# A change to a kernel

A Trainium2 kernel in raw Bass. Each change is traced through the code before it is run; then its result is given, and at the end why.

## The inputs

From the reference program:

~~~python
kernel_name = 'mk_decoder_postln_d1_seqx_r8_cc8c5e'
~~~

The reference program's inputs, by name, type and shape:

~~~text
x: float32 [32, 64, 256]
ctx_2048: float32 [32, 64, 256]
L0_attn_w_project: float32 [768, 256]
L0_attn_w_out: float32 [256, 256]
L0_xattn_Wq: float32 [64, 64]
L0_xattn_bq: float32 [64]
L0_xattn_Wk: float32 [64, 64]
L0_xattn_bk: float32 [64]
L0_xattn_Wv: float32 [64, 64]
L0_xattn_bv: float32 [64]
L0_xattn_Wo: float32 [64, 64]
L0_xattn_bo: float32 [64]
L0_ffn_w1: float32 [1024, 256]
L0_ffn_b1: float32 [1024]
L0_ffn_ln_g: float32 [1024]
L0_ffn_ln_b: float32 [1024]
L0_ffn_w2: float32 [256, 1024]
L0_ffn_b2: float32 [256]
~~~

## The kernel

This version passes the check below. Parts that the changes do not touch are left out, as marked.

~~~python
import itertools
from contextlib import ExitStack
import numpy as np
import concourse.bass as bass
from concourse import mybir
ALU = mybir.AluOpType
ACT = mybir.ActivationFunctionType
AXL = mybir.AxisListType
F32 = mybir.dt.float32
BF16 = mybir.dt.bfloat16
F16 = mybir.dt.float16
P = 128
D = 256
NPAIR = 16
SEQ = 64
SH, SD = 16, 16
XH, XC = 8, 8
INNER = 1024
EPS = 1e-5
MASK = -4.0e9
ROUND = 12582912.0
ROUND16, OFF16 = ROUND + 0x6600, 1536.0
PART_SLOT = {"q": (0, 1, 2), "k": (1, 2, 0)}
HALF, HH = 64, XH // 2
# ... lines 25 to 31 left out
class Pair:
    def __init__(self, turn, off):
        self.turn, self.off = turn, off
# ... lines 35 to 37 left out
        self.ring, self.rounds = off % 3, off // 3
        self.slot, self.laps = off % 4, off // 4
    def plus(self, n):
        return Pair(self.turn, self.off + n)
class Event:
    def __init__(self, sem, steps):
        self.sem, self.steps = sem, steps
    def at(self, pair, step):
        return self.steps * pair.v + step
def build_layer(nc, x, xT, ctx, wpT, woT, xW, xB, rows, w1T, w2T, attn_tables, rotary_tables, out):
    with ExitStack() as outer:
        es = outer
        def sb(name, shape, dt=F32):
            return es.enter_context(nc.sbuf_tensor(name, shape, dt))
        def bank(name, dt=F32):
            return es.enter_context(nc.psum_tensor(name, [P, 2048 // (4 if dt == F32 else 2)], dt))
        def sem(name):
            return es.enter_context(nc.semaphore(name))
# ... lines 56 to 71 left out
        w1f, w2f = sb("w1f", [P, 2 * INNER]), sb("w2f", [P, 8 * D])
        w1q, w2q = sb("w1q", [P, 2, INNER], BF16), sb("w2q", [P, 8, D], BF16)
        row_tab = sb("row_tab", [P, SEQ + D + 3 * INNER])
        bvr, b2r = row_tab[:, 0:SEQ], row_tab[:, SEQ:SEQ + D]
# ... lines 76 to 82 stand in the diff
        halves = sb("halves", [P, NPAIR])
        rnd, rnd16, nrnd16 = sb("rnd", [P, 1]), sb("rnd16", [P, 1]), sb("nrnd16", [P, 1])
        identh = sb("identh", [P, P], F16)
# ... lines 86 to 91 left out
        g_b = [bank(f"g_b{n}") for n in range(2)]
# ... lines 93 to 98 left out
        GROUPS = (slice(0, NPAIR - 2), slice(NPAIR - 2, NPAIR - 1), slice(NPAIR - 1, NPAIR))
        phase_a = outer.enter_context(ExitStack())
        es = phase_a
        X = sb("X", [P, 2, D])
# ... lines 103 to 148 left out
        parts_hbm = {n: [nc.dram_tensor(f"parts_{n}{p}", (4, P, D), BF16, kind="Internal").ap() for p in range(2)] for n in "qk"}
        mrow = [[sem(f"mrow{p}{b}") for b in range(2)] for p in range(3)]
        mx_ps, mx_red = event("mx_ps", 16), event("mx_red", 16)
# ... lines 152 to 158 stand in the diff
        def wait(eng, ev, pair, step):
            eng.wait_ge(ev.sem, ev.at(pair, step))
        def carry_wait():
            nc.vector.tensor_copy(unused[:], half[:])
        def real(pair):
            return 0 <= pair.v < NPAIR
        def fresh(pair):
            return real(pair) and pair.v > 2
        def has(pair, back):
            return not isinstance(pair.v, int) or pair.v >= back
# ... lines 169 to 185 left out
        def at_copy(act, i, g):
# ... lines 187 to 189 left out
            nc.scalar.activation(AT[:, :], g_b[g][:, 0:D], ACT.Identity, bias=xb["v"]).then_inc(at_sb.sem, 1)
        def square_sum(act, i):
# ... lines 192 to 194 left out
            nc.scalar.activation(sqs[:].unsqueeze(1), XALL[:, bass.ds(i.v, 1), :], ACT.Square,
                                 accum_out=sumsq[:, bass.ds(i.v, 1)]).then_inc(s_sq, 1)
        def u_norm(dve, i, b, g):
# ... lines 198 to 207 left out
            nc.vector.tensor_tensor(AN[:, :, b, :].rearrange("p u (h c) -> p u h c", c=XC), sums[:, :, :, 0:XC],
                                    RD[:].rearrange("p (u h) -> p u h", u=2).unsqueeze(3).broadcast_to([P, 2, XH, XC]),
                                    ALU.mult).then_inc(u_nrm.sem, 1)
        def norm2_stats(dve, i, g):
# ... lines 212 to 215 left out
            nc.vector.scalar_tensor_tensor(out=Y2[:].unsqueeze(1), in0=g_b[g][:, 0:D].unsqueeze(1), scalar=xb["o"],
                                           in1=XALL[:, bass.ds(i.v, 1), :], op0=ALU.add, op1=ALU.add).then_inc(ln2.sem, 1)
            wait(dve, ln2, i, 1)
            nc.vector.bn_stats(st2[:], Y2[:]).then_inc(ln2.sem, 1)
            wait(dve, ln2, i, 2)
            nc.vector.bn_aggr(mv2[:], st2[:]).then_inc(ln2.sem, 1)
        def norm2(act, i):
            wait(act, ln2, i, 6)
            nc.scalar.activation(XALL[:, i.v, :], Y2[:], ACT.Identity, bias=rs2[:, 2:3], scale=rs2[:, 1:2]).then_inc(ln2.sem, 1)
        def norm2_max(dve, i):
            wait(dve, ln2, i, 7)
            nc.vector.tensor_reduce(amax[:, bass.ds(i.v, 1)], XALL[:, bass.ds(i.v, 1), :], AXL.X, ALU.max,
                                    apply_absolute_value=True).then_inc(s_amax, 1)
        def rstd(pool, ev, i, mv, rs):
            wait(pool, ev, i, 3)
            nc.gpsimd.tensor_tensor(rs[:, 0:1], mv[:, 1:2], epsc[:], ALU.add).then_inc(ev.sem, 1)
            wait(pool, ev, i, 4)
            nc.gpsimd.tensor_tensor(rs[:, 1:2], rs[:, 0:1], half[:], ALU.pow).then_inc(ev.sem, 1)
            wait(pool, ev, i, 5)
            nc.gpsimd.tensor_scalar(rs[:, 2:3], mv[:, 0:1], rs[:, 1:2], -1.0, ALU.mult, ALU.mult).then_inc(ev.sem, 1)
        def mean_square(dve, n):
            c = GROUPS[n]
            dve.wait_ge(s_sq, c.stop)
            nc.vector.tensor_scalar(sumsq[:, c], sumsq[:, c], 1.0 / D, EPS, ALU.mult, ALU.add).then_inc(s_pow, 1)
        def mean_power(pool, n):
            c = GROUPS[n]
            pool.wait_ge(s_pow, 2 * n + 1)
            nc.gpsimd.tensor_tensor(rms[:, c], sumsq[:, c], halves[:, c], ALU.pow).then_inc(s_pow, 1)
        def factors(dve, n):
            def link(ins, step):
                ins.then_inc(s_st, 1)
                dve.wait_ge(s_st, 5 * n + step)
# ... lines 248 to 259 left out
        def _(sp):
            def load_x(a):
                if has(a, 2):
                    wait(sp, ln1, a.plus(-2), 1)
                sp.dma_start(X[:, a.p, :], x[bass.ds(a.v, 1)].rearrange("o p d -> (o p) d")).then_inc(ld_x[a.p], 16)
# ... lines 265 to 274 left out
            def store_parts(n, j):
                if has(j, 2):
                    sp.wait_ge(expand[n][j.plus(-2).ring], NEXPAND * (j.plus(-2).rounds + 1))
                wait(sp, split[n], j, 5)
                dst = parts_hbm[n][j.p].rearrange("t r x -> r t x")
                for slots, parts in (((0, 2), (0, 2)), ((2, 4), (1, 3))) if n == "q" else (((0, 3), (0, 3)), ((3, 4), (1, 2))):
                    sp.dma_start(dst[:, slice(*slots)], part[n][:, slice(*parts)]).then_inc(stored[n][j.p], 16)
            def expand_rows(n, j):
                if has(j, 3):
                    wait(sp, e_ps, j.plus(-3), 16)
                elif n == "k":
                    sp.wait_ge(s_pad[j.ring], 2)
# ... lines 287 to 336 left out
            def body(i):
# ... lines 338 to 356 left out
                if i.v == 0:
                    sp.dma_start(w1f[:].rearrange("p (k n) -> p k n", k=2), w1T.rearrange("(k p) n -> p k n", p=P)).then_inc(ld_ffn, 16)
                    sp.dma_start(w2f[:].rearrange("p (k n) -> p k n", k=8), w2T.rearrange("(k p) n -> p k n", p=P)).then_inc(ld_ffn, 16)
# ... lines 360 to 364 left out
        def _(pe):
            last_read = {}
            def use(bank, ev, pair, step):
                if bank.name in last_read:
                    pe.wait_ge(*last_read[bank.name])
                last_read[bank.name] = (ev.sem, ev.at(pair, step))
# ... lines 371 to 379 left out
            def v_proj(a, bank):
                pe.wait_ge(ld_xT[a.p], 16 * (a.uses + 1))
                ps = use(bank, vs_sb, a, 3)
                for k in range(2):
                    last = nc.tensor.matmul(ps[:, 0:D], XT[:, a.p, k, :], wp[:, k, 2 * D:3 * D], start=k == 0, stop=k == 1)
                last.then_inc(vs_ps.sem, 1)
# ... lines 386 to 409 left out
            def self_pv(a):
# ... lines 411 to 414 left out
                for j in range(8):
                    for b in range(2):
                        col = P * (j // 4) + SEQ * b
# ... lines 418 to 445 left out
            def max_ready(i, n):
                if n == 0:
                    pe.wait_ge(expand["q"][i.ring], NEXPAND * (i.rounds + 1))
                    pe.wait_ge(expand["k"][i.ring], NEXPAND * (i.rounds + 1))
                if has(i, 1) or n >= 2:
                    pe.wait_ge(mx_red.sem, 16 * i.v + n - 1)
            def max_head(i, n, k):
                b, u, q, low = n // 8, (n // 4) % 2, (n % 4) // 2, HALF * (1 - n % 2)
                h = 2 * q + k
                m = nc.tensor.matmul(mx_b[n % 2][:, D * k:D * k + D],
                                     QA[low:low + K_MAX, 2 * i.ring + b, h, P * u:P * u + P],
                                     KA[low:low + K_MAX, 2 * i.ring + b, h, :], start=True, stop=True)
# ... lines 458 to 468 left out
            def exp_ready(i, n):
                b = n // 8
                if n % 8 == 0:
                    pe.wait_ge(mrow[i.ring][b], NMROW * (i.rounds + 1))
                if has(i, 1) or n >= 2:
                    pe.wait_ge(e_sb.sem, 16 * i.v + n - 1)
            def exp_head(i, n, k):
                b, s4, sc, low = n // 8, (n // 4) % 2, (n // 2) % 2, HALF * (n % 2)
                h = 2 * s4 + k
                m = nc.tensor.matmul(e_b[n % 2][:, D * k:D * k + D],
                                     KA[low:low + K_EXP, 2 * i.ring + b, h, P * sc:P * sc + P],
                                     QA[low:low + K_EXP, 2 * i.ring + b, h, :], start=True, stop=True)
                if k == 1:
                    m.then_inc(e_ps.sem, 1)
            def pv_quad(i, m):
                b, s4, sc = m // 4, (m // 2) % 2, m % 2
                if m % 4 == 0:
                    wait(pe, xv_sb, i, 1)
                    if b == 1:
                        wait(pe, u_sb, i, 1)
                    elif has(i, 1):
                        wait(pe, u_sb, i.plus(-1), 2)
                wait(pe, e_sb, i, 2 * m + 2)
                for j in range(4):
                    last = nc.tensor.matmul(u_b[32 * j:32 * j + 32, D * s4:D * s4 + D],
# ... lines 494 to 504 stand in the diff
                for s in range(16):
                    ahead, n = tile_at(i, s + AHEAD)
# ... lines 507 to 510 left out
                        exp_ready(i, s)
                        exp_head(i, s, 0)
                    if real(ahead):
# ... lines 514 to 523 stand in the diff
                        rotary_proj("q", g_b[1], j)
                    if s == 3 and real(prev):
                        u_transpose(pe, prev, 1, use(g_b[2], u_nrm, prev, 4))
                    if s == 4 and fresh(a):
                        scores(a)
                    if s == 5 and real(prev):
# ... lines 530 to 555 stand in the diff
                pe.wait_ge(ld_wv, 16)
                v_proj(p0, mx_b[0])
                rotary_proj("k", e_b[0], p0)
# ... lines 559 to 566 left out
                v_proj(p1, mx_b[0])
# ... lines 568 to 574 left out
                v_proj(p2, e_b[0])
# ... lines 576 to 578 left out
            pv_quad(Pair(0, NPAIR - 1), 7)
        @block.scalar
        def _(act):
# ... lines 582 to 615 left out
            def mt_copy(i, b, g):
                wait(act, mt_ps, i, b + 1)
                before = i.plus(b - 1)
                if b == 1 or has(i, 1):
                    act.wait_ge(mrow[before.ring][1 - b], NMROW * (before.rounds + 1))
# ... lines 621 to 627 left out
            def u_copy(i, b):
                wait(act, pv, i, 4 * b + 4)
                if b == 1:
                    wait(act, ut_ps, i, 1)
                elif has(i, 1):
                    wait(act, ut_ps, i.plus(-1), 2)
                nc.scalar.activation(US[:].rearrange("p s t -> p (s t)"), u_b[:, :], ACT.Copy).then_inc(u_sb.sem, 1)
            def norm1(a):
                wait(act, ln1, a, 6)
                nc.scalar.activation(XALL[:, a.v, :], Y1[:], ACT.Identity, bias=rs1[:, 2:3], scale=rs1[:, 1:2]).then_inc(ln1.sem, 1)
            def xv_copy(v):
                wait(act, xv_ps, v, 1)
                if has(v, 2):
                    wait(act, pv, v.plus(-2), 8)
                act.wait_ge(s_ones, 1)
# ... lines 643 to 656 stand in the diff
            act.wait_ge(s_init, NINIT)
            nc.scalar.activation(warm[:], half[:], ACT.Exp)
            def prologue():
# ... lines 660 to 676 left out
                self_exp(p2, 0)
            def body(i):
                prev, nxt, j, a = i.plus(-1), i.plus(1), i.plus(2), i.plus(3)
# ... lines 680 to 691 stand in the diff
                        at_copy(act, prev, 2)
                    if s == 7 and real(nxt):
                        xv_copy(nxt)
# ... lines 695 to 701 stand in the diff
                    if s == 12 and real(a):
                        pt_copy(a)
                    if s == 13 and real(prev):
                        norm2(act, prev)
                    if s == 13 and real(a):
                        ao_copy(a)
                    if s == 15 and real(i.plus(4)):
# ... lines 709 to 718 stand in the diff
        def k_mask(eng, ops, a, c, ev):
            wait(eng, qk_sb, a, 1)
            if has(a, 1):
                wait(eng, sc_ps, a.plus(-1), 1)
            ops.tensor_tensor(KM[:, c], QK[:, 2 + c, :].unsqueeze(1).broadcast_to([P, 4, P]),
                      kmask.unsqueeze(2).broadcast_to([P, 4, P]), ALU.mult).then_inc(ev[c].sem, 1)
# ... lines 725 to 728 left out
        def self_norm(eng, ops, a):
            wait(eng, s_sum, a, 2)
            ops.tensor_tensor(SP[:], SP[:], srec[:].unsqueeze(2).broadcast_to([P, SH, SEQ]),
                              ALU.mult).then_inc(s_norm.sem, 1)
        def split_parts(eng, ops, n, j):
# ... lines 734 to 736 left out
            ops.tensor_tensor(full[n][:], a, b, ALU.add).then_inc(ev.sem, 1)
# ... lines 738 to 740 left out
            ops.tensor_tensor(part[n][:, s0, :], a, b, ALU.add).then_inc(ev.sem, 1)
            wait(eng, ev, j, 2)
            ops.tensor_tensor(part[n][:, s1, :], full[n][:], part[n][:, s0, :], ALU.subtract).then_inc(ev.sem, 1)
            wait(eng, ev, j, 3)
            ops.tensor_tensor(full[n][:], full[n][:], part[n][:, s0, :], ALU.subtract).then_inc(ev.sem, 1)
            wait(eng, ev, j, 4)
            ops.tensor_tensor(part[n][:, s2, :], full[n][:], part[n][:, s1, :], ALU.subtract).then_inc(ev.sem, 1)
        @block.vector
        def _(dve):
            def row_max(a, r):
                if r == 1:
                    wait(dve, sc_ps, a, 1)
                nc.vector.tensor_reduce(smax[:].rearrange("p (c r k) -> p c r k", c=2, r=2)[:, :, r],
                                        g_b[r][:, :].rearrange("p (c k s) -> p c k s", c=2, s=SEQ),
                                        AXL.X, ALU.max).then_inc(sc_sub.sem, 1)
            def minus_max(a, r):
# ... lines 757 to 759 left out
                nc.vector.tensor_tensor(SP[:].rearrange("p (c r k) s -> p c r k s", c=2, r=2)[:, :, r],
                                        g_b[r][:, :].rearrange("p (c k s) -> p c k s", c=2, s=SEQ),
                                        smax[:].rearrange("p (c r k) -> p c r k", c=2, r=2)[:, :, r].unsqueeze(3)
                                        .broadcast_to([P, 2, 4, SEQ]), ALU.subtract).then_inc(sc_sub.sem, 1)
            def self_sum(a):
# ... lines 765 to 767 left out
                nc.vector.tensor_reduce(ssum[:], SP[:], AXL.X, ALU.add).then_inc(s_sum.sem, 1)
                wait(dve, s_sum, a, 1)
                nc.vector.reciprocal(srec[:], ssum[:]).then_inc(s_sum.sem, 1)
            def norm1_stats(a):
# ... lines 772 to 775 left out
                nc.vector.tensor_tensor(Y1[:], g_b[1][:, 0:D], X[:, a.p, :], ALU.add).then_inc(ln1.sem, 1)
                wait(dve, ln1, a, 1)
                nc.vector.bn_stats(st1[:], Y1[:]).then_inc(ln1.sem, 1)
                wait(dve, ln1, a, 2)
                nc.vector.bn_aggr(mv1[:], st1[:]).then_inc(ln1.sem, 1)
            def rotate(n, bank, j):
# ... lines 782 to 784 left out
                for m, tab in ((0, cos), (1, sin)):
                    nc.vector.scalar_tensor_tensor(out=rot[n][:, m, :], in0=bank[:, D * m:D * m + D],
                                                   scalar=xb[n + "AB"[m]], in1=tab[:],
                                                   op0=ALU.add, op1=ALU.mult).then_inc(ro_sb[n].sem, 1)
            def max_tile(i, n):
# ... lines 790 to 793 left out
                nc.vector.tensor_reduce(MX[:, b, e, 2 * q:2 * q + 2, u],
                                        mx_b[n % 2][:, :].rearrange("p (e s) -> p e s", e=2),
                                        AXL.X, ALU.max).then_inc(mx_red.sem, 1)
            def mt_low(i, b, g):
# ... lines 798 to 815 stand in the diff
                own = slice(HALF * r, HALF * r + HALF)
                nc.vector.tensor_copy(identb[own, :].rearrange("p (b t) -> p b t", b=2),
                                      ident[own, own].unsqueeze(1).broadcast_to([HALF, 2, HALF])).then_inc(s_tab, 1)
            nc.vector.tensor_copy(maskb[:], mask.unsqueeze(1).broadcast_to([P, 8, SEQ])).then_inc(s_tab, 1)
            def body(i):
                prev, nxt, j, a = i.plus(-1), i.plus(1), i.plus(2), i.plus(3)
                for s in range(16):
# ... lines 823 to 829 left out
                    if s == 3 and real(prev):
                        u_norm(dve, prev, 1, 2)
                    if s == 4 and fresh(a):
# ... lines 833 to 835 left out
                    if s == 7 and fresh(a):
# ... lines 837 to 839 left out
                    if s == 9 and real(a) and not fresh(a):
# ... lines 841 to 843 left out
                    if s == 10 and fresh(a):
                        rotate("k", g_b[2], a)
                    if s == 10 and real(prev):
                        norm2_stats(dve, prev, 1)
                    if s == 13 and real(i):
                        u_norm(dve, i, 0, 1)
                    if s == 14 and real(prev):
# ... lines 851 to 866 stand in the diff
                row_max(p0, 1)
                row_max(p0, 0)
# ... lines 869 to 892 left out
        def _(pool):
            for t, v in ((epsc, EPS), (half, -0.5)):
# ... lines 895 to 897 left out
            for t, v in ((ones, 1.0), (halves, -0.5), (rnd, ROUND), (rnd16, ROUND16), (nrnd16, -OFF16)):
# ... lines 899 to 919 left out
            def body(i):
                prev, j, a = i.plus(-1), i.plus(2), i.plus(3)
# ... lines 922 to 941 left out
        H = sb("H", [P, NPAIR, INNER])
        QB = sb("QB", [P, 2, D])
        QT = sb("QT", [P, 2, 2, P], BF16)
        YB = sb("YB", [P, 2, INNER])
        SQ = sb("SQ", [P, INNER])
        Q2 = sb("Q2", [P, 2, INNER])
        Q2T = sb("Q2T", [P, 2, 8, P], BF16)
        sth, mvh, nmh = sb("sth", [P, 2, 12]), sb("mvh", [P, 2, 2]), sb("nmh", [P, 2, 1])
        sc = sb("sc", [P, NPAIR, 8])
        Z, stz, mvz, nmz = sb("Z", [P, 3, D]), sb("stz", [P, 2, 6]), sb("mvz", [P, 2, 2]), sb("nmz", [P, 2, 1])
        base, root = sb("base", [P, 2, 3]), sb("root", [P, 4, 3])
        O = sb("O", [P, 2, D])
        qb, qt_ps, qt_sb = event("qb"), event("qt_ps"), event("qt_sb")
        f_ps, f_sb, silu, xb2 = event("f_ps"), event("f_sb"), event("silu"), event("xb2")
        gelu, hn, shift = event("gelu"), event("hn", 3), event("shift")
        zs, zg, yn, ymax, sqr = event("zs"), event("zg"), event("yn"), event("ymax"), event("sqr")
        s_base, s_root, fac = sem("s_base"), sem("s_root"), event("fac", 4)
        qd, q2_ps, q2_sb, z_ps = event("qd"), event("q2_ps"), event("q2_sb"), event("z_ps")
        zn, zshift, on = event("zn", 3), event("zshift"), event("on")
# ... lines 961 to 964 left out
        f_b = [es.enter_context(nc.psum_tensor(f"f_b{n}", [P, INNER], F32)) for n in range(2)]
# ... lines 966 to 968 left out
        z_b = [bank(f"z_b{n}") for n in range(2)]
        block = es.enter_context(nc.Block())
        last = Pair(0, NPAIR - 1)
        TURNS1, TURNS2 = NPAIR + 3, NPAIR + 9
        def low_half(words):
            return words.bitcast(F16).rearrange("p (n two) -> p n two", two=2)[:, :, 0]
        def pair_at(t, lag):
            return Pair(0, t - lag) if 0 <= t - lag < NPAIR else None
# ... lines 977 to 982 stand in the diff
                if i := pair_at(t, 3):
                    wait(act, f_sb, i, 1)
                    nc.scalar.activation(H[:, i.v, :], YB[:, i.p, :], ACT.Silu).then_inc(silu.sem, 1)
                if i := pair_at(t, 0):
# ... lines 987 to 989 left out
                    nc.scalar.activation(QT[:, i.p].rearrange("p k t -> p (k t)"), t_b[i.p][:, 0:D],
                                         ACT.Identity, bias=nrnd16[:]).then_inc(qt_sb.sem, 1)
            def second_values(t):
                if i := pair_at(t, 3):
                    wait(act, shift, i, 1)
                    nc.scalar.activation(H[:, i.v, :], H[:, i.v, :], ACT.Identity, bias=nmh[:, i.p, 0:1],
                                         scale=root[:, (i.v + LAG_G) % 4, 0:1]).then_inc(zs.sem, 1)
                if i := pair_at(t, 0):
                    wait(act, silu, i, 1)
                    nc.scalar.activation(H[:, i.v, :], H[:, i.v, :], ACT.Gelu).then_inc(gelu.sem, 1)
                j = pair_at(t, 6)
                if j:
                    wait(act, fac, j, 3)
                    if has(j, 2):
                        wait(act, q2_ps, j.plus(-2), 1)
                    nc.scalar.activation(Q2[:, j.p, :], H[:, j.v, :], ACT.Identity, bias=rnd16[:],
                                         scale=sc[:, j.v, 6:7]).then_inc(qd.sem, 1)
                if i := pair_at(t, 4):
                    wait(act, yn, i, 1)
                    if has(i, 1):
                        wait(act, sqr, i.plus(-1), 1)
                    nc.scalar.activation(SQ[:], H[:, i.v, :], ACT.Square, accum_out=sc[:, i.v, 0:1]).then_inc(sqr.sem, 1)
                if j:
                    wait(act, q2_ps, j, 1)
                    if has(j, 2):
                        wait(act, z_ps, j.plus(-2), 1)
                    nc.scalar.activation(Q2T[:, j.p].rearrange("p k t -> p (k t)"), r_b[j.p][:, :],
                                         ACT.Identity, bias=nrnd16[:]).then_inc(q2_sb.sem, 1)
# ... lines 1018 to 1024 left out
            for t in range(TURNS2):
                second_values(t)
        @block.gpsimd
        def _(pool):
# ... lines 1029 to 1035 stand in the diff
                    wait(pool, zshift, z, 1)
                    if has(z, 2):
# ... lines 1038 to 1044 stand in the diff
                    pool.sem_inc(s_root, 1)
            mean_power(pool, 1)
            rstd(pool, ln2, last, mv2, rs2)
            mean_power(pool, 2)
            for n in range(NPAIR):
                wait(pool, qb, Pair(0, n), 1)
                nc.gpsimd.tensor_tensor(XALL[:, n, :], XALL[:, n, :], b2r, ALU.add).then_inc(xb2.sem, 1)
            for t in range(TURNS2):
                turn(t)
        @block.tensor
        def _(pe):
            def first_product(t):
                if i := pair_at(t, 0):
# ... lines 1058 to 1063 left out
                if i := pair_at(t, 1):
# ... lines 1065 to 1067 left out
                    for c in range(2):
                        for k in range(2):
                            m = nc.tensor.matmul(f_b[i.p][:, 512 * c:512 * c + 512], QT[:, i.p, k, :],
                                                 w1q[:, k, 512 * c:512 * c + 512], start=k == 0, stop=k == 1)
                    m.then_inc(f_ps.sem, 1)
            def second_product(j):
# ... lines 1074 to 1080 left out
                if has(j, 2):
                    wait(pe, zn, j.plus(-2), 1)
                for k in range(8):
                    m = nc.tensor.matmul(z_b[j.p][:, 0:D], Q2T[:, j.p, k, :], w2q[:, k, :], start=k == 0, stop=k == 7)
                m.then_inc(z_ps.sem, 1)
# ... lines 1086 to 1093 left out
            for n in range(NPAIR):
                second_product(Pair(0, n))
        @block.vector
        def _(dve):
            def quantise(i):
                if has(i, 2):
                    wait(dve, qt_ps, i.plus(-2), 1)
                nc.vector.tensor_scalar(QB[:, i.p, :], XALL[:, i.v, :], mul1[:, i.v:i.v + 1], ROUND16,
                                        ALU.mult, ALU.add).then_inc(qb.sem, 1)
            def first_bias(i):
                wait(dve, f_ps, i, 1)
                if has(i, 2):
# ... lines 1106 to 1175 stand in the diff
                if t == 1:
                    u_norm(dve, last, 1, 1)
                if t == 4:
# ... lines 1179 to 1183 left out
                if i := pair_at(t, 0):
                    quantise(i)
                if i := pair_at(t, 2):
                    first_bias(i)
# ... lines 1188 to 1194 stand in the diff
                j = Pair(0, n)
                wait(sp, on, j, 1)
                sp.dma_start(out[j.v], O[:, j.p, :]).then_inc(st_o[j.p], 16)
            for p in range(2):
                sp.wait_ge(st_o[p], 16 * (NPAIR // 2))
# ... lines 1200 to 1252 left out
~~~

## The check

Each version is built for the chip and then run in the instruction-level simulator with its race detector on. The run must end, and the outputs must be finite and agree with the reference within bounds. A version can fail by a data race, a semaphore race, a deadlock, NaN or inf, wrong values, a read of memory that it has not written, or a refusal by the build. The simulator fills memory that was never written with NaN and refuses most reads of bytes that still belong to an earlier tile.

## Change 1, to the kernel above

~~~diff
--- before.py
+++ after.py
@@ -76,7 +76,8 @@
         gam, bet, b1r = (row_tab[:, SEQ + D + INNER * k:SEQ + D + INNER * (k + 1)] for k in range(3))
         XALL = sb("XALL", [P, NPAIR, D])
         ones = sb("ones", [P, P])
-        wsum, wmean, winv = sb("wsum", [P, 2]), sb("wmean", [P, 2]), sb("winv", [P, 2])
+        wsum, wtot = sb("wsum", [P, 2, 4]), sb("wtot", [P, 2])
+        wmean, winv = sb("wmean", [P, 2]), sb("winv", [P, 2])
         amax, sumsq, rms = sb("amax", [P, NPAIR]), sb("sumsq", [P, NPAIR]), sb("rms", [P, NPAIR])
         ceil1, inv1 = sb("ceil1", [P, NPAIR]), sb("inv1", [P, NPAIR])
         mul1, deq1 = sb("mul1", [P, NPAIR]), sb("deq1", [P, NPAIR])
@@ -152,7 +153,9 @@
         mt_ps, mt_sb = event("mt_ps", 2), event("mt_sb", 4)
         e_ps, e_sb, pv = event("e_ps", 16), event("e_sb", 16), event("pv", 8)
         s_wabs, s_wtot, s_wq = sem("s_wabs"), sem("s_wtot"), sem("s_wq")
-        s_wround, s_wclip = sem("s_wround"), [sem(f"s_wclip{k}") for k in range(2)]
+        s_wround, s_wclip = sem("s_wround"), sem("s_wclip")
+        WEIGHTS = [((w1f, w1q, k // 4, k % 4), (w2f, w2q, k // 4, k % 4))[k // 4] for k in range(8)]
+        W_SUM, W_TOTAL, W_ROUND = 2, 6, 7
         NEXPAND, NSTORE = 16 * 4, 16 * 2
         NMROW = 16 * 2
         block = es.enter_context(nc.Block())
@@ -494,11 +497,14 @@
                                             VA[:, i.p, sc, b, 4 * s4 + j, :], PB[:, (2 * m + j % 2) % 4, j // 2, :],
                                             start=sc == 0, stop=sc == 1)
                 last.then_inc(pv.sem, 1)
+            def pv_step(v, m):
+                late = int(v >= NPAIR - 2)
+                return 16 * v + 2 * m + 2 + late
             def weight_total(g):
                 use(g_b[g], Event(s_wq, 0), Pair(0, 0), 1)
-                pe.wait_ge(s_wabs, 2)
+                pe.wait_ge(s_wabs, 8)
                 pe.wait_ge(s_late, NLATE)
-                nc.tensor.matmul(g_b[g][:, 0:2], ones[:], wsum[:], start=True, stop=True).then_inc(s_wtot, 1)
+                nc.tensor.matmul(g_b[g][:, 0:8], ones[:], wsum[:].rearrange("p k c -> p (k c)"), start=True, stop=True).then_inc(s_wtot, 1)
             pe.wait_ge(ld_wp, 16)
             def body(i):
                 prev, nxt, j, a = i.plus(-1), i.plus(1), i.plus(2), i.plus(3)
@@ -514,10 +520,10 @@
                         max_head(ahead, n, 1)
                     if real(i):
                         exp_head(i, s, 1)
-                    if s == 0 and fresh(a):
+                    if real(prev) and pv_step(prev.v, 7) == 16 * i.v + s:
+                        pv_quad(prev, 7)
+                    if s == 1 and fresh(a):
                         qk_proj(a, g_b[2])
-                    if s == 1 and real(prev):
-                        pv_quad(prev, 7)
                     if s == 2 and real(i):
                         max_transpose(i, 1, 0)
                     if s == (2 if i.v >= 0 else 5) and real(j):
@@ -530,26 +536,27 @@
                         att_transpose(pe, prev, use(g_b[2], at_sb, prev, 1))
                     if s == 7 and real(nxt):
                         xv_proj(nxt)
-                    if s == 8 and fresh(a):
+                    if s == 9 and fresh(a):
                         rotary_proj("k", g_b[2], a)
                     if s == 9 and real(prev):
                         x_out_proj(pe, prev, use(g_b[1], ln2, prev, 1))
                     if s == 10 and real(nxt):
                         max_transpose(nxt, 0, 0)
+                    if s == 12 and real(i.plus(4)):
+                        v_proj(i.plus(4), g_b[0])
                     if s == 12 and real(a):
                         transpose_p(a)
                     if s == 13 and real(i):
                         u_transpose(pe, i, 0, use(g_b[1], u_nrm, i, 2))
                     if s == 13 and real(a):
                         self_pv(a)
-                    if s == 13 and i.v == 13:
+                    if s == 13 and i.v == W_TOTAL:
                         weight_total(2)
-                    if s == 14 and real(i.plus(4)):
-                        v_proj(i.plus(4), g_b[0])
                     if s == 15 and real(a):
                         out_proj(a)
-                    if s >= 3 and s % 2 and real(i):
-                        pv_quad(i, s // 2 - 1)
+                    for m in range(7):
+                        if real(i) and pv_step(i.v, m) == 16 * i.v + s:
+                            pv_quad(i, m)
             def prologue():
                 p0, p1, p2 = (Pair(0, n) for n in range(3))
                 qk_proj(p0, g_b[2])
@@ -643,14 +650,16 @@
                 nc.scalar.activation(VA[:, v.p].rearrange("p s b h c -> p (s b) h c")[:, :, :, 0:XC],
                                      g_b[1][:, 0:D].rearrange("p (q h c) -> p q h c", q=4, h=XH),
                                      ACT.Copy).then_inc(xv_sb.sem, 1)
-            def weight_sum(k):
+            def weight_sum(n):
+                w, q, k, c = WEIGHTS[n]
                 act.wait_ge(ld_ffn, 48)
-                nc.scalar.activation((w1q, w2q)[k][:].rearrange("p k n -> p (k n)"), (w1f, w2f)[k][:], ACT.Abs,
-                                     accum_out=wsum[:, k:k + 1]).then_inc(s_wabs, 1)
-            def weight_round(k):
-                act.wait_ge(s_wq, 2)
+                nc.scalar.activation(q[:].rearrange("p k n -> p (k n)")[:, 512 * c:512 * c + 512], w[:, 512 * c:512 * c + 512],
+                                     ACT.Abs, accum_out=wsum[:, k, c:c + 1]).then_inc(s_wabs, 1)
+            def weight_round(n):
+                w, q, k, c = WEIGHTS[n]
+                act.wait_ge(s_wq, 3)
                 act.wait_ge(s_late, NLATE)
-                nc.scalar.activation((w1f, w2f)[k][:], (w1f, w2f)[k][:], ACT.Identity, bias=rnd[:],
+                nc.scalar.activation(w[:, 512 * c:512 * c + 512], w[:, 512 * c:512 * c + 512], ACT.Identity, bias=rnd[:],
                                      scale=winv[:, k:k + 1]).then_inc(s_wround, 1)
             act.dma_start(XT[:, 0], xT[0]).then_inc(ld_xT[0], 16)
             act.dma_start(att_tab[:], attn_tables).then_inc(ld_att, 16)
@@ -680,12 +689,12 @@
                 for s in range(16):
                     if real(i):
                         exp_tile(i, s)
+                    if s == int(i.v == NPAIR - 1) and real(prev):
+                        u_copy(prev, 1)
                     if s == 0 and real(j):
                         norm1(j)
                     if s == 0 and fresh(a):
                         qk_copy(a, g_b[2])
-                    if s == 1 and real(prev):
-                        u_copy(prev, 1)
                     if s == 1 and real(i):
                         mt_copy(i, 1, 0)
                     if s == 5 and real(prev):
@@ -695,7 +704,7 @@
                     if s == 7 and fresh(a):
                         self_exp(a, 1)
                         self_exp(a, 0)
-                    if s == 9 and real(i):
+                    if s == 8 + int(i.v >= NPAIR - 2) and real(i):
                         u_copy(i, 0)
                     if s == 9 and real(nxt):
                         mt_copy(nxt, 0, 0)
@@ -709,10 +718,10 @@
                         v_copy(i.plus(4), g_b[0])
                     if s == 15 and real(prev):
                         square_sum(act, prev)
-                    if i.v == 13 and s in (7, 9):
-                        weight_sum((s - 7) // 2)
-                    if i.v == 14 and s in (1, 3):
-                        weight_round((s - 1) // 2)
+                    if s in (3, 11) and W_SUM <= i.v < W_SUM + 4:
+                        weight_sum(2 * (i.v - W_SUM) + s // 8)
+                    if s in (3, 11) and W_ROUND <= i.v < W_ROUND + 4:
+                        weight_round(2 * (i.v - W_ROUND) + s // 8)
             prologue()
             bodies(act, body)
             u_copy(Pair(0, NPAIR - 1), 1)
@@ -798,18 +807,22 @@
                 wait(dve, mt_sb, i, 2 * b + 1)
                 nc.vector.scalar_tensor_tensor(out=MR[32:48, :], in0=g_b[g][0:16, 0:P], scalar=-1.0, in1=MR[0:16, :],
                                                op0=ALU.mult, op1=ALU.subtract).then_inc(mt_sb.sem, 1)
-            def weight_clip(k, step):
-                w, q = ((w1f, w1q), (w2f, w2q))[k]
+            def weight_clip(n, step):
+                w, q, k, c = WEIGHTS[n]
+                cols = slice(512 * c, 512 * c + 512)
                 if step == 0:
-                    dve.wait_ge(s_wround, k + 1)
-                    nc.vector.tensor_scalar(w[:], w[:], ROUND, 1.0, ALU.subtract, ALU.min).then_inc(s_wclip[k], 1)
+                    dve.wait_ge(s_wround, n + 1)
+                    nc.vector.tensor_scalar(w[:, cols], w[:, cols], ROUND, 1.0, ALU.subtract, ALU.min).then_inc(s_wclip, 1)
                 else:
-                    dve.wait_ge(s_wclip[k], 1)
-                    nc.vector.tensor_scalar(q[:].rearrange("p k n -> p (k n)"), w[:], -1.0, None, ALU.max).then_inc(s_wclip[k], 1)
+                    dve.wait_ge(s_wclip, 2 * n + 1)
+                    nc.vector.tensor_scalar(q[:].rearrange("p k n -> p (k n)")[:, cols], w[:, cols],
+                                            -1.0, None, ALU.max).then_inc(s_wclip, 1)
             def weight_scale():
                 dve.wait_ge(s_wtot, 1)
-                nc.vector.tensor_scalar(wmean[:], g_b[2][:, 0:2], 1.0 / (D * INNER), 1e-5, ALU.mult, ALU.max).then_inc(s_wq, 1)
+                nc.vector.tensor_reduce(wtot[:], g_b[2][:, 0:8].rearrange("p (k c) -> p k c", k=2), AXL.X, ALU.add).then_inc(s_wq, 1)
                 dve.wait_ge(s_wq, 1)
+                nc.vector.tensor_scalar(wmean[:], wtot[:], 1.0 / (D * INNER), 1e-5, ALU.mult, ALU.max).then_inc(s_wq, 1)
+                dve.wait_ge(s_wq, 2)
                 nc.vector.reciprocal(winv[:], wmean[:]).then_inc(s_wq, 1)
             dve.wait_ge(ld_att, 16)
             for r in range(2):
@@ -851,16 +864,14 @@
                         norm2_max(dve, prev)
                     if s == 15 and real(a):
                         norm1_stats(a)
-                    if s == 14 and i.v == 13:
+                    if s == 14 and i.v == W_TOTAL:
                         weight_scale()
                     if s == 4 and i.v == NPAIR - 1:
                         mean_square(dve, 0)
                     if s == 11 and i.v == NPAIR - 1:
                         factors(dve, 0)
-                    if s in (5, 9) and i.v == 14:
-                        weight_clip(0, s // 4 - 1)
-                    if s in (3, 7) and i.v == 15:
-                        weight_clip(1, s // 4)
+                    if s in (6, 8, 13, 14) and W_ROUND <= i.v < W_ROUND + 4:
+                        weight_clip(2 * (i.v - W_ROUND) + s // 12, s in (8, 14))
             def prologue():
                 p0, p1, p2 = (Pair(0, n) for n in range(3))
                 k_mask(dve, nc.vector, p0, 0, km)
@@ -977,6 +988,8 @@
         LAG_G, LAG_N, LAG_Z = 1, 5, 7
         BASES = list(itertools.accumulate(sum(pair_at(t, lag) is not None for lag in (LAG_G, LAG_N, LAG_Z))
                                           for t in range(TURNS2)))
+        DRAIN = NPAIR + LAG_G
+        ROOTS = list(itertools.accumulate(1 if t < DRAIN else 2 for t in range(TURNS2)))
         @block.scalar
         def _(act):
             def first_values(t):
@@ -1029,7 +1042,7 @@
             def turn(t):
                 if i := pair_at(t, 4):
                     wait(pool, yn, i, 1)
-                if i := pair_at(t, 3):
+                if (i := pair_at(t, 3)) and i.v != NPAIR - 1:
                     wait(pool, zs, i, 1)
                     nc.gpsimd.tensor_tensor(H[:, i.v, :], H[:, i.v, :], gam, ALU.mult).then_inc(zg.sem, 1)
                 if z := pair_at(t, 8):
@@ -1038,7 +1051,15 @@
                         pool.wait_ge(st_o[z.p], 16 * z.uses)
                     nc.gpsimd.tensor_scalar(O[:, z.p, :], Z[:, z.ring, :], root[:, (z.v + LAG_Z) % 4, 2:3], nmz[:, z.p, 0:1],
                                             ALU.mult, ALU.add).then_inc(on.sem, 1)
-                if BASES[t] > (BASES[t - 1] if t else 0):
+                if t >= DRAIN:
+                    for col, lag in ((1, LAG_N), (2, LAG_Z)):
+                        if pair_at(t, lag):
+                            pool.wait_ge(s_base, BASES[t - 1] + 1 + (1 if col == 1 else BASES[t] - BASES[t - 1]))
+                            nc.gpsimd.tensor_tensor(root[:, t % 4, col:col + 1], base[:, t % 2, col:col + 1], halves[:, 0:1],
+                                                    ALU.pow).then_inc(s_root, 1)
+                        else:
+                            pool.sem_inc(s_root, 1)
+                elif BASES[t] > (BASES[t - 1] if t else 0):
                     pool.wait_ge(s_base, BASES[t] + 1)
                     nc.gpsimd.tensor_tensor(root[:, t % 4, :], base[:, t % 2, :], halves[:, 0:3], ALU.pow).then_inc(s_root, 1)
                 else:
@@ -1106,70 +1127,115 @@
                     wait(dve, silu, i.plus(-2), 1)
                 nc.vector.scalar_tensor_tensor(out=YB[:, i.p, :], in0=f_b[i.p][:], scalar=deq1[:, i.v:i.v + 1],
                                                in1=b1r, op0=ALU.mult, op1=ALU.add).then_inc(f_sb.sem, 1)
+            def row_added(j):
+                if j.v == NPAIR - 1:
+                    wait(dve, zs, j, 1)
+                    nc.vector.tensor_tensor(H[:, j.v, :], H[:, j.v, :], gam, ALU.mult).then_inc(zg.sem, 1)
+                wait(dve, zg, j, 1)
+                nc.vector.tensor_tensor(H[:, j.v, :], H[:, j.v, :], bet, ALU.add).then_inc(yn.sem, 1)
+            def row_ceiling(f, prev):
+                nc.vector.tensor_scalar(sc[:, f.v, 4:5], sc[:, f.v, 1:2], prev[:, 1:2], 1e-5,
+                                        ALU.mult, ALU.max).then_inc(fac.sem, 1)
+            def row_inverse(f):
+                wait(dve, fac, f, 1)
+                nc.vector.reciprocal(sc[:, f.v, 5:6], sc[:, f.v, 4:5]).then_inc(fac.sem, 1)
+            def row_factors(f, prev):
+                wait(dve, fac, f, 2)
+                nc.vector.tensor_scalar(sc[:, f.v, 6:7], sc[:, f.v, 5:6], prev[:, 1:2], 127.0,
+                                        ALU.mult, ALU.mult).then_inc(fac.sem, 1)
+                nc.vector.tensor_scalar(sc[:, f.v, 7:8], sc[:, f.v, 4:5], wmean[:, 1:2], 1.0 / 127.0,
+                                        ALU.mult, ALU.mult).then_inc(fac.sem, 1)
+            def shift_h(g, prev):
+                if has(g, 2):
+                    wait(dve, zs, g.plus(-2), 1)
+                nc.vector.tensor_scalar(nmh[:, g.p, 0:1], mvh[:, g.p, 0:1], prev[:, 0:1], -1.0,
+                                        ALU.mult, ALU.mult).then_inc(shift.sem, 1)
+            def shift_z(o, prev):
+                if has(o, 2):
+                    wait(dve, on, o.plus(-2), 1)
+                nc.vector.tensor_scalar(nmz[:, o.p, 0:1], mvz[:, o.p, 0:1], prev[:, 2:3], -1.0,
+                                        ALU.mult, ALU.mult).then_inc(zshift.sem, 1)
+            def base_n(s, t):
+                wait(dve, sqr, s, 1)
+                nc.vector.tensor_scalar(base[:, t % 2, 1:2], sc[:, s.v, 0:1], 1.0 / INNER, EPS,
+                                        ALU.mult, ALU.add).then_inc(s_base, 1)
+            def row_max_abs(j):
+                wait(dve, yn, j, 1)
+                nc.vector.tensor_reduce(sc[:, j.v, 1:2], H[:, j.v, :], AXL.X, ALU.max,
+                                        apply_absolute_value=True).then_inc(ymax.sem, 1)
+            def z_sum(z):
+                wait(dve, z_ps, z, 1)
+                wait(dve, xb2, z, 1)
+                if has(z, 3):
+                    wait(dve, on, z.plus(-3), 1)
+                nc.vector.scalar_tensor_tensor(out=Z[:, z.ring, :], in0=z_b[z.p][:, 0:D], scalar=sc[:, z.v, 7:8],
+                                               in1=XALL[:, z.v, :], op0=ALU.mult, op1=ALU.add).then_inc(zn.sem, 1)
+            def z_stats(z):
+                wait(dve, zn, z, 1)
+                nc.vector.bn_stats(stz[:, z.p, :], Z[:, z.ring, :]).then_inc(zn.sem, 1)
+            def z_base(z, t):
+                wait(dve, zn, z, 2)
+                nc.vector.bn_aggr(mvz[:, z.p, :], stz[:, z.p, :]).then_inc(zn.sem, 1)
+                wait(dve, zn, z, 3)
+                nc.vector.tensor_scalar(base[:, t % 2, 2:3], mvz[:, z.p, 1:2], EPS, None, ALU.add).then_inc(s_base, 1)
             def turn(t):
                 i, j, z = pair_at(t, LAG_G), pair_at(t, 4), pair_at(t, LAG_Z)
                 if j:
-                    wait(dve, zg, j, 1)
-                    nc.vector.tensor_tensor(H[:, j.v, :], H[:, j.v, :], bet, ALU.add).then_inc(yn.sem, 1)
+                    row_added(j)
                 if t > LAG_G:
-                    dve.wait_ge(s_root, t)
+                    dve.wait_ge(s_root, ROOTS[t - 1])
                 f, g, o = pair_at(t, LAG_N + 1), pair_at(t, LAG_G + 1), pair_at(t, LAG_Z + 1)
                 prev = root[:, (t - 1) % 4, :]
                 if f:
-                    nc.vector.tensor_scalar(sc[:, f.v, 4:5], sc[:, f.v, 1:2], prev[:, 1:2], 1e-5,
-                                            ALU.mult, ALU.max).then_inc(fac.sem, 1)
+                    row_ceiling(f, prev)
                 if g:
-                    if has(g, 2):
-                        wait(dve, zs, g.plus(-2), 1)
-                    nc.vector.tensor_scalar(nmh[:, g.p, 0:1], mvh[:, g.p, 0:1], prev[:, 0:1], -1.0,
-                                            ALU.mult, ALU.mult).then_inc(shift.sem, 1)
+                    shift_h(g, prev)
                 if f:
-                    wait(dve, fac, f, 1)
-                    nc.vector.reciprocal(sc[:, f.v, 5:6], sc[:, f.v, 4:5]).then_inc(fac.sem, 1)
+                    row_inverse(f)
                 if o:
-                    if has(o, 2):
-                        wait(dve, on, o.plus(-2), 1)
-                    nc.vector.tensor_scalar(nmz[:, o.p, 0:1], mvz[:, o.p, 0:1], prev[:, 2:3], -1.0,
-                                            ALU.mult, ALU.mult).then_inc(zshift.sem, 1)
+                    shift_z(o, prev)
                 if f:
-                    wait(dve, fac, f, 2)
-                    nc.vector.tensor_scalar(sc[:, f.v, 6:7], sc[:, f.v, 5:6], prev[:, 1:2], 127.0,
-                                            ALU.mult, ALU.mult).then_inc(fac.sem, 1)
-                    nc.vector.tensor_scalar(sc[:, f.v, 7:8], sc[:, f.v, 4:5], wmean[:, 1:2], 1.0 / 127.0,
-                                            ALU.mult, ALU.mult).then_inc(fac.sem, 1)
+                    row_factors(f, prev)
                 if s := pair_at(t, LAG_N):
-                    wait(dve, sqr, s, 1)
-                    nc.vector.tensor_scalar(base[:, t % 2, 1:2], sc[:, s.v, 0:1], 1.0 / INNER, EPS,
-                                            ALU.mult, ALU.add).then_inc(s_base, 1)
+                    base_n(s, t)
                 if i:
                     wait(dve, gelu, i, 1)
                     for c in range(2):
                         nc.vector.bn_stats(sth[:, i.p, 6 * c:6 * c + 6], H[:, i.v, 512 * c:512 * c + 512]).then_inc(hn.sem, 1)
                 if z:
-                    wait(dve, z_ps, z, 1)
-                    wait(dve, xb2, z, 1)
-                    if has(z, 3):
-                        wait(dve, on, z.plus(-3), 1)
-                    nc.vector.scalar_tensor_tensor(out=Z[:, z.ring, :], in0=z_b[z.p][:, 0:D], scalar=sc[:, z.v, 7:8],
-                                                   in1=XALL[:, z.v, :], op0=ALU.mult, op1=ALU.add).then_inc(zn.sem, 1)
+                    z_sum(z)
                 if i:
                     wait(dve, hn, i, 2)
                     nc.vector.bn_aggr(mvh[:, i.p, :], sth[:, i.p, :]).then_inc(hn.sem, 1)
                 if z:
-                    wait(dve, zn, z, 1)
-                    nc.vector.bn_stats(stz[:, z.p, :], Z[:, z.ring, :]).then_inc(zn.sem, 1)
+                    z_stats(z)
                 if i:
                     wait(dve, hn, i, 3)
                     nc.vector.tensor_scalar(base[:, t % 2, 0:1], mvh[:, i.p, 1:2], EPS, None, ALU.add).then_inc(s_base, 1)
                 if z:
-                    wait(dve, zn, z, 2)
-                    nc.vector.bn_aggr(mvz[:, z.p, :], stz[:, z.p, :]).then_inc(zn.sem, 1)
-                    wait(dve, zn, z, 3)
-                    nc.vector.tensor_scalar(base[:, t % 2, 2:3], mvz[:, z.p, 1:2], EPS, None, ALU.add).then_inc(s_base, 1)
+                    z_base(z, t)
                 if j:
-                    wait(dve, yn, j, 1)
-                    nc.vector.tensor_reduce(sc[:, j.v, 1:2], H[:, j.v, :], AXL.X, ALU.max,
-                                            apply_absolute_value=True).then_inc(ymax.sem, 1)
+                    row_max_abs(j)
+            def drain(t):
+                j, z, prev = pair_at(t, 4), pair_at(t, LAG_Z), root[:, (t - 1) % 4, :]
+                if j:
+                    row_added(j)
+                dve.wait_ge(s_root, ROOTS[t - 1] - int(t > DRAIN))
+                if f := pair_at(t, LAG_N + 1):
+                    row_ceiling(f, prev)
+                    row_inverse(f)
+                    row_factors(f, prev)
+                if s := pair_at(t, LAG_N):
+                    base_n(s, t)
+                if j:
+                    row_max_abs(j)
+                if o := pair_at(t, LAG_Z + 1):
+                    dve.wait_ge(s_root, ROOTS[t - 1])
+                    shift_z(o, prev)
+                if z:
+                    z_sum(z)
+                    z_stats(z)
+                    z_base(z, t)
             nc.vector.memset(base[:], 1.0).then_inc(s_base, 1)
             mean_square(dve, 1)
             for t in range(TURNS1):
@@ -1188,7 +1254,7 @@
                 if t == 9:
                     factors(dve, 2)
             for t in range(TURNS2):
-                turn(t)
+                (turn if t < DRAIN else drain)(t)
         @block.sync
         def _(sp):
             for n in range(NPAIR):
~~~

### Trace

1. The diff, hunk by hunk.
- Buffers: `wsum` grows to [P,2,4]; `wtot` [P,2] is new.
- Semaphores: `s_wclip` becomes one semaphore; `WEIGHTS`, `W_SUM`, `W_TOTAL`, `W_ROUND` are new.
- PE: `pv_step` places the `pv_quad` calls; `weight_total` waits for 8 and writes `g_b[2][:, 0:8]`; `qk_proj` goes to s=1, k `rotary_proj` to s=9, `v_proj` to s=12 on `g_b[0]`, `weight_total` to pair 6.
- ACT: weight sums and rounds in eight chunks of 512; both `u_copy` calls move.
- DVE: eight clips, `weight_scale` in three steps, new placements.
- Second phase: `DRAIN`, `ROOTS`; Pool skips one gamma product and splits `root` into columns from `DRAIN`; the DVE turn is cut into helpers, plus `drain(t)`.

2. Weight sums. `WEIGHTS[n]` gives k = n//4 and c = n%4. ACT runs `weight_sum(2 * (i.v - W_SUM) + s // 8)`: pair 2 gives n=0,1 and pair 5 gives n=6,7, so all eight `wsum` columns are written. A 512 chunk of a 2048-column tile ends at 2048 for c=3. `pe.wait_ge(s_wabs, 8)` at pair 6 covers them all. The matmul has 8 fp32 columns, within one bank, and `"p (k c) -> p k c"` with k=2 groups them as they were written.

3. Scale. `s_wq` runs 1 (reduce), 2 (mean), 3 (reciprocal), each step behind its wait. The PE records `(s_wq, 1)` as the last read of `g_b[2]`; the reduce, which is the bank's reader, makes that first increment. `act.wait_ge(s_wq, 3)` covers `winv`. A DVE reduce with one PSUM input and an SBUF output is legal.

4. Rounds and clips. At pair 7, rounds n=0 (s=3) and n=1 (s=11) run; clips run at s=6 (n=0, step 0), s=8 (n=0, step 1), s=13 (n=1, step 0) and s=14 (n=1, step 1). `s_wclip` goes 1,2,3,4 and the second-step waits are 1 and 3, so `2 * n + 1` is exact. Pair 10 ends with n=7. Does a clip on `w1q` overtake the Abs output there? It follows `s_wround`, which follows `s_wq`, which follows all eight sums; ordered.

5. `pv_quad` placement. For v=0, m=0 falls at s=2, m=3 at s=8, m=6 at s=14 and m=7 at the next pair's s=0. For v=14 and 15 each is one later, and pair 15's m=7 is the explicit tail call. Can PE at s=2 block ACT? It waits for `exp_tile(0, 1)`, behind ACT's step 0: `qk_copy` there needs `qk_proj` at PE s=1, issued earlier, and `u_copy(prev, 1)` needs m=7 at s=0, also earlier. For m=4 at s=10, `u_sb` comes from `u_copy(i, 0)` at s=8, after m=3 at s=8. For v=14 these are 11, 9 and 9. At pair 15 the copy of pair 14 stands at s=1, matching its m=7. No cycle shows.

6. Other moves. K projection at s=9 precedes DVE's `rotate("k", g_b[2], a)` at s=10. `v_proj` at s=12 follows `max_transpose(nxt, 0, 0)` at s=10 and its recorded reader. Whether `transpose_p` wants `g_b[0]` is in lines left out, as is the bank that `self_pv` uses before `weight_total`; these stay open.

7. Pool's roots. `DRAIN` = 16 + 1 = 17 and `TURNS2` = 25. `ROOTS[16]` = 17, `ROOTS[17]` = 19, `ROOTS[20]` = 25, `ROOTS[21]` = 27. At t=17, column 1 waits for `BASES[16] + 2`, the column-1 base that `base_n` posts first, and column 2 waits for `BASES[17] + 1`. At t=18 DVE waits for 18, then for 19 before `shift_z`. The counts agree.

8. `sem_inc` at t=21. The Trainium skill's PSUM page says a sequencer instruction may fire while earlier engine work is still in flight. Could count 26 arrive ahead of turn 20's powers? Pool's turn 21 first does `wait(pool, zshift, z, 1)` for z=13, and DVE posts that only after `dve.wait_ge(s_root, ROOTS[t - 1])`, which is 25. The powers have completed by then. `base` slot t%2 is rewritten only after turn t-2's powers, through the same counter.

9. `drain` against `turn`: which pieces can be dropped at t ≥ 17? The `i` piece uses lag 1, whose last t is 1+15 = 16; dropping it is right. The `g` piece is `pair_at(t, LAG_G + 1)`, lag 2, whose last t is 2+15 = 17. So at t=17, `pair_at(17, 2)` is Pair(0, 15), a live pair. Does `drain(17)` call `shift_h`? Its printed body has `row_added`, `row_ceiling`, `row_inverse`, `row_factors`, `base_n`, `row_max_abs`, `shift_z`, `z_sum`, `z_stats`, `z_base`. There is no `shift_h`. The dispatcher is `(turn if t < DRAIN else drain)(t)`, so t=17 goes to `drain`.

10. Consequence. `turn` runs t=2..16 with g=0..14, giving `shift` 15 increments. ACT's `second_values(18)` has i = pair_at(18, 3) = Pair(0, 15) and runs `wait(act, shift, i, 1)`; with one step per pair, as one increment per `shift_h` implies, the target is 1·15+1 = 16. Could another line supply it? `shift_h` is the only place printed that increments `shift`, and an unchanged left-out line cannot call this newly defined helper. An old extra increment would have given the former code more than its one per pair.

11. The stall spreads. ACT stops at turn 18 before the last `zs`. DVE's `drain(19)` has j=15 and `row_added` waits `zs` for pair 15, so DVE stops. Pool at turn 19 waits `yn` for pair 15, which follows it. PE lacks later `Q2` work. `out` is never completed, since SP waits `on`.

12. Remaining places. `row_added` for pair 15 is consistent with Pool's `i.v != NPAIR - 1`: DVE takes over gamma and increments `zg`. New operands there are SBUF tensors with legal dtypes. SBUF growth is 32 bytes per partition.

13. Weighing. The lost `shift_h` for pair 15 is certain on every schedule: 15 increments against a wait for 16. The left-out bank choices in step 6 could stall earlier, but that would also be a deadlock. Nothing traced shows a race, a wrong value or a refusal before it. The forecast is a simulator stop with ACT waiting on `shift` at second-phase turn 18.

Verdict before the run: it deadlocks (chance of passing: 3 in 100).

### Result

The version deadlocked.

~~~text
DeadlockException: Deadlock detected!
simulate(): machine quiescent with 14 timeline(s) still parked — deadlock:
  Core 0: ACT is stuck at I-8529 (Activation, kernel.py:1008): shift (Sem194) is 15 and must be >= 16. Everything found on this core that adds to it has run; DVE I-9741 (TensorScalarPtr, kernel.py:1151) is the last in program order.
  Core 0: PE is stuck at I-9161 (EventSemaphore, just before kernel.py:1099): qd (Sem203) is 12 and must be >= 13. ACT I-8532 (Activation, kernel.py:1018) would add 1, but comes 2 instructions after I-8529, where ACT is stuck; 3 more instructions would ad
~~~

## Trying a fix

Steps 9 and 10 found it: the ACT line's shift, 15 against 16, is the `shift_h` for pair 15 missing from `drain(17)`. PE's qd, 12 against 13, follows from ACT's stop; that line is cut. `drain` must supply the call; no other lag piece is dropped.

~~~diff
--- before.py
+++ after.py
@@ -1222,4 +1222,6 @@
                     row_added(j)
                 dve.wait_ge(s_root, ROOTS[t - 1] - int(t > DRAIN))
+                if g := pair_at(t, LAG_G + 1):
+                    shift_h(g, prev)
                 if f := pair_at(t, LAG_N + 1):
                     row_ceiling(f, prev)
~~~

At t=17 the wait is for 17, so column 0 of `root` from turn 16 is ready, and `shift` reaches 16. The added wait for `zs` of pair 13 is met by ACT's turn 16, which needs nothing from `drain(17)`. Later `root` writes touch only columns 1 and 2. The counts of the last turns, never reached in the failed run, agree on paper; a hidden fault there is the remaining risk. Chance of passing: 88 in 100.

The patched version passed the check.

The run confirms that the missing `shift_h` caused the stop and that the last turns' counts hold in the simulator; the patched version was not run on a chip. The patch cures the fault and gives up no part of the change. "no other lag piece is dropped" is too wide: `drain` also lacks the `i` piece, harmlessly, since its last turn is 16. The threshold `DRAIN` could be another place to mend; moving it also moves Pool's split.

## Why change 1 failed

A wait needs increments that add up to at least its target, and the code shows both sides. Before the change `turn` ran for every t in `range(TURNS2)` with the shift code inline, so no live pair could miss it. On a chip the wait would hang too: the Trainium skill's page on debugging hangs lists unsatisfiable semaphore waits as a cause (not run).

The trace in hindsight. Steps 9 and 10 decided it, and the run of the patched version agrees with them. Of the knock-on stalls in step 11, the printed message shows only PE's.



Step 6 left the use of `g_b[0]` and `g_b[2]` open because lines are left out. The patch leaves those lines alone and the patched version passes, so the check finds no fault there; this settles nothing about a chip.

To carry over. When a software-pipelined loop gets a cut-down tail body, compute for each piece the tail drops its lag plus the last pair index. The tail may start only after the largest of these, unless it keeps the pieces that are still live, as the patch does, or their work is done elsewhere.
